# A change to a kernel

A Trainium2 kernel in Tile for eight cores. Each change is traced through the code before it is run; then its result is given, and at the end why.

## The inputs

The reference program's inputs, by name, type and shape, before any split over the cores:

~~~text
L0_attn_x: bfloat16 [8, 512, 128]
L0_ffn_gate_weight: bfloat16 [64, 128]
L0_ffn_e_bias: bfloat16 [64]
L0_ffn_w1: bfloat16 [64, 64, 128]
L0_ffn_w2: bfloat16 [64, 128, 64]
L0_ffn_w3: bfloat16 [64, 64, 128]
L0_ffn_shared_gate: bfloat16 [128, 128]
L0_ffn_shared_up: bfloat16 [128, 128]
L0_ffn_shared_down: bfloat16 [128, 128]
~~~

## The kernel

This version passes the check below.

~~~python
import ml_dtypes
import numpy as np
import concourse.bass as bass
from concourse import mybir
BF = mybir.dt.bfloat16
FP16 = mybir.dt.float16
F32 = mybir.dt.float32
ACT = mybir.ActivationFunctionType
ALU = mybir.AluOpType
AX = mybir.AxisListType
GROUPS = [list(range(8))]
def input_shard_spec():
    a = ("core_a", "core_b", "hbm")
    return {
        "L0_attn_x": (a, None, None),
        "L0_ffn_w1": (a, None, None),
        "L0_ffn_w2": (a, None, None),
        "L0_ffn_w3": (a, None, None),
    }
def kernel(tc, ins, outs):
    nc = tc.nc
    x, gate, ebias = ins["L0_attn_x"], ins["L0_ffn_gate_weight"], ins["L0_ffn_e_bias"]
    w1, w2, w3 = ins["L0_ffn_w1"], ins["L0_ffn_w2"], ins["L0_ffn_w3"]
    sg, su, sd = ins["L0_ffn_shared_gate"], ins["L0_ffn_shared_up"], ins["L0_ffn_shared_down"]
    out = outs[0]
    bf = ml_dtypes.bfloat16
    ident = np.eye(128, dtype=np.float32)
    c = np.arange(896)[None, :]
    ustep = (c - 384 >= np.arange(128)[:, None]).astype(np.float32)
    cb_np = ustep.astype(bf)
    p = np.arange(128)
    tiny = np.broadcast_to(-(np.arange(64) + 1) * 1e-20, (128, 64)).astype(np.float32)
    hmask = (p[:, None] // 8 == np.arange(16)[None, :]).astype(np.float32)
    ca_np = np.concatenate([ident.astype(bf), hmask.view(bf), hmask.astype(bf)], axis=1)
    cf_np = np.concatenate([tiny, ident], axis=1).astype(np.float32)
    lt_np = -(np.arange(9)[None, :] < np.arange(8)[:, None]).astype(np.float32)
    lt_np[:, 8] = 128.5
    ca_d = nc.inline_tensor(ca_np, name="ca_tab")
    cb_d = nc.inline_tensor(cb_np, name="cb_tab")
    cf_d = nc.inline_tensor(cf_np, name="cf_tab")
    lt_d = nc.inline_tensor(lt_np, name="lt_tab")
    wk_d = nc.dram_tensor("wk_dram", [64, 512], BF)
    xh_d = nc.dram_tensor("xh_dram", [16, 512, 8], BF)
    from contextlib import ExitStack
    BANK = 2048
    with ExitStack() as es:
        cp = es.enter_context(tc.sbuf_pool(name="const", bufs=1))
        wp = es.enter_context(tc.sbuf_pool(name="work", bufs=2))
        fb = es.enter_context(tc.sbuf_pool(name="fb", bufs=1))
        pp = es.enter_context(tc.psum_pool(name="pp", bufs=1))
        def ptile(shape, dt, tag, bank, bufs=1):
            return pp.tile(shape, dt, name=tag, tag=tag, offset=bank * BANK, bufs=bufs)
        def rt(shape, dt=F32):
            return ptile(shape, dt, "rt", 7)
        nmh = cp.tile([128, 1], F32, name="nmh")
        nc.gpsimd.memset(nmh[:], -0.5)
        euler = cp.tile([128, 1], F32, name="euler")
        nc.gpsimd.memset(euler[:], float(np.e))
        zero = cp.tile([128, 512], BF, name="zero")
        nc.vector.memset(zero[:], 0.0)
        def warm(n, width=512):
            pz = ptile([128, 512], F32, "po", 6)
            for _ in range(n):
                nc.tensor.matmul(pz[:, 0:width], zero[:, 0:128], zero[:, 0:width], start=True, stop=True)
        ones = cp.tile([128, 1], BF, name="ones")
        nc.gpsimd.memset(ones[:], 1.0)
        mean_w = cp.tile([128, 1], BF, name="mean_w")
        nc.gpsimd.memset(mean_w[:], 1.0 / 512)
        xm = cp.tile([128, 4, 16, 128], BF, name="xm")
        nc.vector.memset(xm[:, 0, 8:16], 0.0)
        nc.vector.memset(xm[:, 1], 0.0)
        nc.gpsimd.memset(xm[:, 2:4], 0.0)
        warm(5)
        ca = cp.tile([128, 176], BF, name="ca")
        nc.scalar.dma_start(out=ca[:], in_=ca_d[:, :])
        x_sb = cp.tile([128, 4, 128], BF, name="x_sb")
        nc.sync.dma_start(out=x_sb[:], in_=x[0].rearrange("(k p) d -> p k d", p=128))
        cf = cp.tile([128, 192], F32, name="cf")
        nc.sync.dma_start(out=cf[:], in_=cf_d[:, :])
        idb = ca[:, 0:128]
        hmb = ca[:, 160:176]
        hm = ca[:, 128:160].bitcast(F32)
        tiny_t, idf = cf[:, 0:64], cf[:, 64:192]
        graw = cp.tile([64, 128], BF, name="graw")
        nc.sync.dma_start(out=graw[:], in_=gate[:, :])
        w13raw = cp.tile([128, 2, 4, 128], BF, name="w13raw")
        w2raw = cp.tile([128, 8, 64], BF, name="w2raw")
        nc.sync.dma_start(out=w13raw[:, 0], in_=w1.rearrange("e f h -> (e f) h").rearrange("(q p) h -> p q h", p=128))
        nc.sync.dma_start(out=w13raw[:, 1], in_=w3.rearrange("e f h -> (e f) h").rearrange("(q p) h -> p q h", p=128))
        nc.sync.dma_start(out=w2raw[:], in_=w2.rearrange("e h f -> h e f"))
        eb_b = cp.tile([128, 64], BF, name="eb_b")
        nc.sync.dma_start(out=eb_b[:], in_=ebias[:].unsqueeze(0).broadcast_to([128, 64]))
        sraw = cp.tile([128, 3, 128], BF, name="sraw")
        nc.sync.dma_start(out=sraw[:, 0], in_=sg[:, :])
        nc.sync.dma_start(out=sraw[:, 1], in_=su[:, :])
        nc.sync.dma_start(out=sraw[:, 2], in_=sd[:, :])
        cb = cp.tile([128, 896], BF, name="cb")
        nc.sync.dma_start(out=cb[:], in_=cb_d[:, 0:896])
        ust = cb[:, 0:896]
        pid = nc.sync.partition_id()
        lt = cp.tile([64, 9], F32, name="lt")
        nc.sync.dma_start(out=lt[:], in_=lt_d[bass.ds(pid, 1), :].broadcast_to([64, 9]))
        xT = cp.tile([128, 512], BF, name="xT")
        pts2 = [ptile([128, 256], BF, "tt", 4, 2) for _ in range(2)]
        for k in range(4):
            nc.tensor.transpose(pts2[k // 2][:, (k % 2) * 128 : (k % 2 + 1) * 128], x_sb[:, k], idb)
        pmu = rt([128, 1])
        for k in range(4):
            nc.tensor.matmul(pmu[:], x_sb[:, k], mean_w[:], start=(k == 0), stop=(k == 3))
        nc.vector.tensor_copy(xT[:, 0:256], pts2[0][:])
        nc.scalar.copy(xT[:, 256:512], pts2[1][:])
        wbc = cp.tile([128, 32, 512], BF, name="wbc")
        xsq = wbc[:, 31]
        nc.scalar.activation(xsq, xT[:], ACT.Square)
        def mask(eng, s, h):
            eng.tensor_scalar(xm[:, s, h], xT[:, s * 128 : (s + 1) * 128], hm[:, h : h + 1], None, ALU.mult)
        for h in list(range(8, 16)) + list(range(8)):
            s0 = 0 if h >= 8 else 1
            nc.sync.dma_start(
                out=xm[8 * h : 8 * h + 8, s0:4, h],
                in_=xT[8 * h : 8 * h + 8, s0 * 128 : 512].rearrange("p (s t) -> p s t", t=128),
            )
        for h in range(2):
            mask(nc.vector, 0, h)
        warm(2)
        musum = cp.tile([128, 1], F32, name="musum")
        muf = cp.tile([128, 16], F32, name="muf")
        mub = cp.tile([128, 2, 16], BF, name="mub")
        nc.vector.tensor_copy(musum[:], pmu[:])
        nc.vector.tensor_scalar(muf[:], hm, musum[:], None, ALU.mult)
        nc.vector.tensor_copy(mub[:, 0], muf[:])
        nc.vector.tensor_tensor(mub[:, 1], muf[:], mub[:, 0], ALU.subtract)
        mu2 = cp.tile([128, 16], BF, name="mu2")
        nc.gpsimd.tensor_tensor(mu2[:], mub[:, 0], mub[:, 0], ALU.mult)
        for h in range(2, 8):
            mask(nc.vector, 0, h)
        scr = wbc[:, 24:30].bitcast(F32).rearrange("p (c a) b -> p c (a b)", a=2)
        sco, prd, slow = scr[:, 0], scr[:, 1], scr[:, 2].rearrange("p (s d) -> p s d", s=4)
        bad = cp.tile([128, 64], BF, name="bad")
        badr = cp.tile([128, 1], BF, name="badr")
        c156 = cp.tile([128, 128], BF, name="c156")
        nc.gpsimd.memset(c156[:], 156.0)
        flag = cp.tile([128, 1], mybir.dt.int32, name="flag")
        nc.gpsimd.memset(slow, 0.0)
        mone = cp.tile([128, 1], F32, name="mone")
        nc.gpsimd.memset(mone[:], -1.0)
        def range_check(pnrm):
            for k in range(4):
                nc.tensor.matmul(pnrm[:, k], xsq[:, k * 128 : (k + 1) * 128], hmb, start=True, stop=False)
                nc.tensor.matmul(pnrm[:, k], c156[:], mu2[:], start=False, stop=True)
            nc.vector.tensor_scalar(bad[:], pnrm.rearrange("p k h -> p (k h)"), 75.0, 0.0, ALU.is_gt, ALU.add, accum_out=badr[:])
        def range_flag():
            pf = rt([128, 1])
            nc.tensor.matmul(pf[:], c156[:], badr[:], start=True, stop=True)
            nc.vector.tensor_copy(flag[:], pf[:])
        def slow_attention():
            rv = nc.gpsimd.value_load(flag[0:1, 0:1], min_val=0, max_val=156 * 128 * 64)
            with tc.If(rv > 0):
                g = nc.gpsimd
                kb = wbc[:, 0:8].rearrange("p a (b d) -> p (a b) d", d=8)
                kc = wbc[:, 8:24].bitcast(F32).rearrange("p (d a) b -> p d (a b)", a=2)
                def tree(v, n, op):
                    while n > 1:
                        n //= 2
                        if op == ALU.add:
                            g.tensor_tensor(v[..., 0:n], v[..., 0:n], v[..., n : 2 * n], ALU.add)
                        else:
                            g.tensor_tensor(v[..., 0:n], v[..., 0:n], v[..., n : 2 * n], ALU.subtract)
                            g.tensor_scalar(v[..., 0:n], v[..., 0:n], 0.0, None, ALU.max)
                            g.tensor_tensor(v[..., 0:n], v[..., 0:n], v[..., n : 2 * n], ALU.add)
                g.dma_start(out=xh_d.rearrange("h (k p) d -> p k h d", p=128)[:, 0], in_=x_sb[:, 0].rearrange("p (h d) -> p h d", d=8))
                for k in range(1, 4):
                    g.dma_start(out=xh_d.rearrange("h (k p) d -> p k h d", p=128)[:, k], in_=x_sb[:, k].rearrange("p (h d) -> p h d", d=8))
                for h in range(16):
                    g.dma_start(out=kb, in_=xh_d[h : h + 1].broadcast_to([128, 512, 8]))
                    km = fb.tile([128, 8], F32, name="km")
                    g.tensor_copy(kc, kb.rearrange("p k d -> p d k"))
                    tree(kc, 512, ALU.add)
                    g.tensor_scalar(km[:], kc[:, :, 0], 1.0 / 512, None, ALU.mult)
                    g.tensor_tensor(kc, kb.rearrange("p k d -> p d k"), km[:].unsqueeze(2).broadcast_to([128, 8, 512]), ALU.subtract)
                    q = fb.tile([128, 8], F32, name="q")
                    o8 = fb.tile([128, 8], F32, name="o8")
                    for s in range(4):
                        g.tensor_tensor(q[:], x_sb[:, s, h * 8 : h * 8 + 8], km[:], ALU.subtract)
                        g.tensor_scalar(sco, kc[:, 0], q[:, 0:1], None, ALU.mult)
                        for d in range(1, 8):
                            g.tensor_scalar(prd, kc[:, d], q[:, d : d + 1], None, ALU.mult)
                            g.tensor_tensor(sco, sco, prd, ALU.add)
                        g.tensor_copy(prd, sco)
                        tree(prd, 512, ALU.max)
                        g.tensor_scalar(sco, sco, prd[:, 0:1], -87.0, ALU.subtract, ALU.max)
                        g.tensor_tensor(sco, euler[:].broadcast_to([128, 512]), sco, ALU.pow)
                        for d in range(8):
                            g.tensor_tensor(prd, sco, kb[:, :, d], ALU.mult)
                            tree(prd, 512, ALU.add)
                            g.tensor_copy(o8[:, d : d + 1], prd[:, 0:1])
                        tree(sco, 512, ALU.add)
                        g.tensor_tensor(sco[:, 0:1], sco[:, 0:1], mone[:], ALU.pow)
                        g.tensor_scalar(slow[:, s, h * 8 : h * 8 + 8], o8[:], sco[:, 0:1], None, ALU.mult)
        V = cp.tile([128, 64, 9], FP16, name="V")
        ck = cp.tile([128, 64], F32, name="ck")
        PE = {mybir.EngineType.PE}
        def prep_values():
            pk2 = rt([128, 2, 4, 16])
            pkey = pk2[:, 0]
            for k in range(4):
                for c in range(2):
                    nc.tensor.matmul(pkey[:, k], xT[:, k * 128 : (k + 1) * 128], mub[:, c], start=(c == 0), stop=(c == 1))
            nc.scalar.activation(ck[:], pkey.rearrange("p k h -> p (k h)"), ACT.Exp, scale=-1.0)
            nc.vector.tensor_copy(V[:, :, 8], ck[:])
            nc.vector.tensor_tensor(
                V[:, :, 0:8],
                x_sb[:].rearrange("p k (h d) -> p (k h) d", d=8),
                ck[:].unsqueeze(2).broadcast_to([128, 64, 8]),
                ALU.mult,
            )
            range_check(pk2[:, 1])
        wmine = cp.tile([128, 3, 512], BF, name="wmine")
        wall = cp.tile([128, 8, 3, 512], BF, name="wall")
        sT = cp.tile([128, 3, 128], BF, name="sT")
        gT = cp.tile([128, 64], F32, name="gT")
        ebp = cp.tile([128, 64], F32, name="ebp")
        def prep_weights():
            for m in range(3):
                ptw = rt([128, 512], BF)
                for q in range(4):
                    src = w13raw[:, m, q] if m < 2 else w2raw[:].rearrange("p e f -> p (e f)")[:, q * 128 : (q + 1) * 128]
                    nc.tensor.transpose(ptw[:, q * 128 : (q + 1) * 128], src, idb)
                    if q == 1:
                        yield
                nc.vector.tensor_copy(wmine[:, m], ptw[:])
                yield
            pts = rt([128, 512], BF)
            for m in range(3):
                nc.tensor.transpose(pts[:, m * 128 : (m + 1) * 128], sraw[:, m], idb)
            nc.tensor.transpose(pts[:, 384:448], graw[:], idb[0:64, 0:64])
            yield
            nc.vector.tensor_copy(sT[:], pts[:, 0:384].rearrange("p (a b) -> p a b", a=3))
            nc.vector.tensor_copy(gT[:], pts[:, 384:448])
            nc.vector.tensor_scalar(ebp[:], eb_b[:], 0.5, None, ALU.add)
            yield
            with tc.collective(replica_groups=GROUPS, shared_outs=[wall[:]], sems=1) as cc:
                (recv,) = cc.sems
                cc.remote_dma_broadcast_einops(
                    wall[:].rearrange("p r m f -> p r (m f)"),
                    wmine[:].rearrange("p m f -> p (m f)"),
                    remote_sem=recv,
                    repeat="R p f -> S p R f",
                )
                yield
                cc.wait_inc(recv, 16, acquire=[wall[:]])
            yield
        x1 = cp.tile([128, 4, 128], F32, name="x1")
        x1T = cp.tile([128, 512], BF, name="x1T")
        Msel = cp.tile([128, 4, 64], BF, name="Msel")
        wTs = cp.tile([64, 512], F32, name="wTs")
        estash = cp.tile([128, 6, 16, 128], BF, name="estash")
        stash_ix = {(1, 0): 0, (2, 0): 1, (3, 0): 2, (2, 1): 3, (3, 1): 4, (3, 2): 5}
        def ln_stats(src):
            st = wp.tile([128, 6], F32, name="st")
            nc.vector.bn_stats(st[:], src)
            mv = wp.tile([128, 2], F32, name="mv", bufs=3)
            nc.vector.bn_aggr(mv[:], st[:])
            ve = wp.tile([128, 1], F32, name="ve")
            rs = wp.tile([128, 1], F32, name="rs", bufs=3)
            nc.gpsimd.tensor_scalar(ve[:], mv[:, 1:2], 1.0, 1e-5, ALU.mult, ALU.add)
            nc.gpsimd.tensor_tensor(rs[:], ve[:], nmh[:], ALU.pow)
            return mv, rs
        def layernorm(dst, src):
            mv, rs = ln_stats(src)
            nc.vector.tensor_scalar(dst, src, mv[:, 0:1], rs[:], ALU.subtract, ALU.mult)
        units = [(s_, h0, nh) for s_, nh in ((0, 2), (1, 2), (2, 4), (3, 8)) for h0 in range(0, 16, nh)]
        def scores(s, h0, nh):
            nk = 4 - s
            w = nh * 128
            ps = ptile([128, 1024], F32, "S", 0, 2)
            for jj in range(nk):
                for c in range(0, w, 512):
                    c1 = min(w, c + 512)
                    nc.tensor.matmul(
                        ps[:, jj * w + c : jj * w + c1],
                        xT[:, (s + jj) * 128 : (s + jj + 1) * 128],
                        xm[:, s, h0 : h0 + nh].rearrange("p h t -> p (h t)")[:, c:c1],
                        start=True,
                        stop=True,
                    )
            es_t = wp.tile([128, 1024], BF, name="es_t", bufs=5)
            nc.scalar.activation(es_t[:, 0 : nk * w], ps[:, 0 : nk * w], ACT.Exp)
            return es_t
        def keep_transposed(s, h0, nh, es_t):
            nk = 4 - s
            if nk == 1:
                return
            ptt = ptile([128, nk - 1, nh, 128], BF, "tt", 4, 2)
            for jj in range(1, nk):
                for i in range(nh):
                    nc.tensor.transpose(ptt[:, jj - 1, i], es_t[:, (jj * nh + i) * 128 : (jj * nh + i + 1) * 128], idb)
            i0 = stash_ix[(s + 1, s)]
            nc.vector.tensor_copy(estash[:, i0 : i0 + nk - 1, h0 : h0 + nh], ptt[:])
        def pv(s, h0, nh, es_t, po):
            for i in range(nh):
                h = h0 + i
                for j in range(4):
                    lhs = (
                        es_t[:, ((j - s) * nh + i) * 128 : ((j - s) * nh + i + 1) * 128]
                        if j >= s
                        else estash[:, stash_ix[(s, j)], h]
                    )
                    nc.tensor.matmul(po[:, h], lhs, V[:, j * 16 + h], start=(j == 0), stop=(j == 3))
        def route(s, po):
            rc = wp.tile([128, 16], F32, name="rc")
            nc.vector.reciprocal(rc[:], po[:, :, 8])
            att = wp.tile([128, 128], F32, name="att")
            nc.vector.tensor_tensor(
                att[:].rearrange("p (h d) -> p h d", d=8),
                po[:, :, 0:8],
                rc[:].unsqueeze(2).broadcast_to([128, 16, 8]),
                ALU.mult,
            )
            nc.vector.copy_predicated(att[:], flag[:].broadcast_to([128, 128]), slow[:, s])
            yield 0
            ys = wp.tile([128, 128], F32, name="ys", bufs=3)
            nc.vector.tensor_tensor(ys[:], att[:], x_sb[:, s], ALU.add)
            mv, rs = ln_stats(ys[:])
            yield 1
            nc.vector.tensor_scalar(x1[:, s], ys[:], mv[:, 0:1], rs[:], ALU.subtract, ALU.mult)
            yield 2
            p1 = ptile([128, 128], F32, "po", 6) if s == 3 else rt([128, 128])
            nc.tensor.transpose(p1[:], x1[:, s], idf)
            yield 3
            x1Tf = wp.tile([128, 128], F32, name="x1Tf")
            if s >= 2:
                nc.scalar.copy(x1Tf[:], p1[:])
                nc.scalar.copy(x1T[:, s * 128 : (s + 1) * 128], p1[:])
            else:
                nc.vector.tensor_copy(x1Tf[:], p1[:])
                nc.gpsimd.tensor_copy(x1T[:, s * 128 : (s + 1) * 128], x1Tf[:])
            yield 4
            pl = rt([128, 64])
            nc.tensor.matmul(pl[:], x1Tf[:], gT[:], start=True, stop=True)
            th = wp.tile([128, 64], F32, name="th", bufs=3)
            nc.scalar.activation(th[:], pl[:], ACT.Tanh, scale=0.5)
            sc = wp.tile([128, 64], F32, name="sc", bufs=3)
            nc.gpsimd.tensor_scalar(sc[:], th[:], 0.5, 0.5, ALU.mult, ALU.add)
            yield 5
            sfc = wp.tile([128, 64], F32, name="sfc")
            nc.vector.scalar_tensor_tensor(sfc[:], th[:], 0.5, ebp[:], ALU.mult, ALU.add)
            m8 = wp.tile([128, 8, 8], F32, name="m8")
            for gidx in range(8):
                nc.vector.max(m8[:, gidx], sfc[:, gidx * 8 : (gidx + 1) * 8])
            gs = wp.tile([128, 8], F32, name="gs")
            nc.vector.tensor_tensor(gs[:], m8[:, :, 0], m8[:, :, 1], ALU.add)
            gm = wp.tile([128, 8], F32, name="gm")
            nc.vector.max(gm[:], gs[:])
            yield 6
            tmp = wp.tile([128, 64], F32, name="tmp", bufs=3)
            nc.vector.scalar_tensor_tensor(
                tmp[:].rearrange("p (a b) -> p a b", b=8),
                gs[:].unsqueeze(2).broadcast_to([128, 8, 8]),
                gm[:, 3:4],
                sfc[:].rearrange("p (a b) -> p a b", b=8),
                ALU.is_ge,
                ALU.mult,
            )
            nc.vector.tensor_tensor(tmp[:], tmp[:], tiny_t, ALU.add)
            t8 = wp.tile([128, 8], F32, name="t8", bufs=3)
            nc.vector.max(t8[:], tmp[:])
            nc.vector.tensor_scalar(Msel[:, s], tmp[:], t8[:, 7:8], None, ALU.is_ge)
            yield 7
            wu = wp.tile([128, 64], F32, name="wu", bufs=3)
            den = wp.tile([128, 1], F32, name="den")
            nc.vector.scalar_tensor_tensor(wu[:], tmp[:], t8[:, 7:8], sc[:], ALU.is_ge, ALU.mult, accum_out=den[:])
            nc.vector.tensor_scalar(den[:], den[:], 1e-20, 0.4, ALU.add, ALU.mult)
            nc.vector.reciprocal(den[:], den[:])
            (nc.gpsimd if s == 0 else nc.vector).tensor_scalar(wu[:], wu[:], den[:], None, ALU.mult)
            yield 8
            pw = rt([64, 128])
            nc.tensor.transpose(pw[:], wu[:], idf)
            yield 9
            nc.scalar.copy(wTs[:, s * 128 : (s + 1) * 128], pw[:])
            yield 10
        prs = cp.tile([128, 17, 2, 512], BF, name="prs")
        def wtile(j, m):
            return sT[:, m] if j == 32 else wall[:, j // 4, m, (j % 4) * 128 : (j % 4 + 1) * 128]
        ffn_units = [(q, t) for t in range(2) for q in range(17)]
        gu = {}
        def ffn_mm(k, fill=0):
            q, t = ffn_units[k]
            tok = slice(256 * t, 256 * t + 256)
            n = 2 if q < 16 else 1
            pair = []
            for m in range(2):
                pm = ptile([128, 2, 256], F32, "G", 4, 2) if m == 0 else ptile([128, 2, 256], F32, "U", 0, 4)
                for _ in range(fill):
                    nc.tensor.matmul(pm[:].rearrange("p a b -> p (a b)"), zero[:, 0:128], zero[:], start=True, stop=True)
                for i in range(n):
                    nc.tensor.matmul(pm[:, i], wtile(2 * q + i, m), x1T[:, tok], start=True, stop=True)
                pair.append(pm)
            gu[k] = pair
        def ffn_act(k, pool):
            q, t = ffn_units[k]
            tok = slice(256 * t, 256 * t + 256)
            n = 2 if q < 16 else 1
            pg, pu = gu.pop(k)
            sl = wp.tile([128, 2, 256], BF, name="sl", bufs=4)
            nc.scalar.activation(sl[:, 0:n], pg[:, 0:n], ACT.Silu)
            if pool:
                ub = wp.tile([128, 2, 256], BF, name="ub", bufs=3)
                nc.scalar.copy(ub[:, 0:n], pu[:, 0:n])
                nc.gpsimd.tensor_tensor(prs[:, q, 0:n, tok], ub[:, 0:n], sl[:, 0:n], ALU.mult)
            else:
                nc.vector.tensor_tensor(prs[:, q, 0:n, tok], pu[:, 0:n], sl[:, 0:n], ALU.mult)
        pws = prep_weights()
        R = {}
        pre = {10: [0], 11: [0], 18: [1], 19: [1], 22: [2]}
        plan = {8: [0], 10: [0], 11: [0], 12: [0], 13: [0], 14: [0], 16: [1], 18: [1], 19: [1], 20: [2], 21: [1], 22: [3, 2]}
        mixed = {mybir.EngineType.PE, mybir.EngineType.Activation, mybir.EngineType.DVE, mybir.EngineType.Pool}
        with tc.manual_schedule(engines=mixed):
            ets = {0: scores(*units[0])}
            prep_values()
            ets[1] = scores(*units[1])
            warm(2)
            po = {}
            for n in range(len(units) + 1):
                if n == 1:
                    range_flag()
                if n == 4:
                    slow_attention()
                for b in pre.get(n, []):
                    next(R[b])
                if n + 2 < len(units):
                    ets[n + 2] = scores(*units[n + 2])
                if n < 1:
                    warm(1)
                if n < len(units):
                    keep_transposed(*units[n], ets[n])
                if n >= 21:
                    ffn_mm(n - 21, 1)
                if n > 0:
                    u = units[n - 1]
                    if u[1] == 0:
                        po[u[0]] = ptile([128, 16, 9], F32, "po", 6)
                    pv(*u, ets.pop(n - 1), po[u[0]])
                    if n == len(units) or units[n][0] != u[0]:
                        R[u[0]] = route(u[0], po[u[0]])
                        next(R[u[0]])
                for b in plan.get(n, []):
                    next(R[b])
                if 2 <= n < 11 or n == 20:
                    next(pws)
            ffn_act(0, True)
            ffn_mm(2, 1)
            next(R[1])
            next(R[2])
            next(R[2])
            ffn_act(1, True)
            ffn_mm(3, 1)
            next(R[3])
            next(R[3])
            next(R[3])
            next(R[3])
            ffn_act(2, True)
            next(R[2])
            next(R[2])
            ffn_mm(4, 1)
            ffn_act(3, True)
            ffn_mm(5, 1)
            next(R[3])
            next(R[3])
            pn = ptile([64, 1], F32, "po", 6)
            for s in range(4):
                nc.tensor.matmul(pn[:], Msel[:, s], ones[:], start=(s == 0), stop=(s == 3))
            cmine = cp.tile([64, 1], F32, name="cmine")
            nc.vector.tensor_copy(cmine[:], pn[:])
            call = cp.tile([64, 9, 1], F32, name="call")
            nc.gpsimd.memset(call[:, 8], 1.0)
            with tc.collective(replica_groups=GROUPS, shared_outs=[call[:, 0:8]], sems=1) as cc:
                (recv,) = cc.sems
                cc.remote_dma_broadcast_einops(call[:, 0:8], cmine[:], remote_sem=recv, repeat="R p f -> S p R f")
                pc = ptile([64, 512], F32, "po", 6)
                for s in range(4):
                    nc.tensor.matmul(pc[:], Msel[:, s], ust[:, 384 - 128 * s : 896 - 128 * s], start=(s == 0), stop=(s == 3))
                ffn_act(4, True)
                for b in (1, 2, 3):
                    next(R[b])
                for b in range(4):
                    next(R[b])
                    next(R[b])
                ffn_act(5, False)
                ffn_mm(6, 1)
                ffn_mm(7)
                cc.wait_inc(recv, 16, acquire=[call[:, 0:8]])
            cl = cp.tile([64, 9], F32, name="cl")
            thr = cp.tile([64, 1], F32, name="thr")
            nc.vector.scalar_tensor_tensor(
                cl[:], call[:].rearrange("p r f -> p (r f)"), 1.0, lt[:], ALU.mult, ALU.mult, accum_out=thr[:]
            )
            wk = cp.tile([64, 512], BF, name="wk")
            nc.vector.scalar_tensor_tensor(wk[:], pc[:], thr[:], wTs[:], ALU.is_le, ALU.mult)
            nc.sync.dma_start(out=wk_d[:, :], in_=wk[:])
            for t in range(2):
                for q0, q1 in ((0, 3), (3, 8), (8, 16)):
                    for h in range(2):
                        nc.sync.dma_start(
                            out=wbc[64 * h : 64 * h + 64, 2 * q0 : 2 * q1, 256 * t : 256 * t + 256],
                            in_=wk_d[4 * q0 : 4 * q1, 256 * t : 256 * t + 256]
                            .rearrange("(j e) t -> e j t", e=2)[h]
                            .unsqueeze(0)
                            .broadcast_to([64, 2 * (q1 - q0), 256]),
                        )
            fin = cp.tile([128, 4, 128], BF, name="fin")
            every = cp.tile([128, 4, 8, 128], BF, name="every")
            pwts = {}
            def weigh(q, t, pool):
                pw_ = wp.tile([128, 2, 256], BF, name="pwp" if pool else "pwt", bufs=5 if pool else 13)
                tok = slice(256 * t, 256 * t + 256)
                (nc.gpsimd if pool else nc.vector).tensor_tensor(pw_[:], prs[:, q, :, tok], wbc[:, 2 * q : 2 * q + 2, tok], ALU.mult)
                pwts[q, t] = pw_
            def open_acc(n):
                acc = ptile([128, 2, 128], F32, "pacc", 6, 2)
                w = n * 128
                nc.tensor.matmul(
                    acc[:].rearrange("p a b -> p (a b)")[:, 0:w], zero[:, 0:128], zero[:, 0:w], start=True, stop=False, skip_group_check=True
                )
                return acc
            def ffn_out(q, t, blocks, acc, last=False):
                for i in range(2 if q < 16 else 1):
                    for n, s in enumerate(blocks):
                        lhs = pwts[q, t][:, i, s * 128 : (s + 1) * 128] if q < 16 else prs[:, 16, 0, 256 * t + s * 128 : 256 * t + (s + 1) * 128]
                        nc.tensor.matmul(acc[:, n], lhs, wtile(2 * q + i, 2), start=False, stop=last, skip_group_check=True)
            def finish(acc, blocks):
                k = len(blocks)
                y2 = wp.tile([128, 2, 128], F32, name="y2")
                nc.vector.tensor_tensor(y2[:, 0:k], acc[:, 0:k], x1[:, blocks[0] : blocks[0] + k], ALU.add)
                stats = [ln_stats(y2[:, i]) for i in range(k)]
                for i, (mv, rs) in enumerate(stats):
                    nc.vector.tensor_scalar(fin[:, blocks[i]], y2[:, i], mv[:, 0:1], rs[:], ALU.subtract, ALU.mult)
            def send(cc, b, sem):
                cc.remote_dma_broadcast_einops(every[:, b], fin[:, b], remote_sem=sem, repeat="R p f -> S p R f")
            def store(b):
                nc.sync.dma_start(out=out.rearrange("r (k p) d -> k p r d", p=128)[b], in_=every[:, b])
            order = [16] + list(range(16))
            on_pool = lambda q: q % 4 == 3
            acc0 = None
            m = 0
            for k in range(6, 34):
                if k + 2 < 34:
                    ffn_mm(k + 2)
                ffn_act(k, k % 4 == 1)
                if k >= 14:
                    if m < 16:
                        weigh(m, 0, on_pool(m))
                    if acc0 is None:
                        acc0 = open_acc(2)
                    if k == 20:
                        ffn_out(16, 0, (0, 1), acc0)
                    if m >= 3 and m - 3 < 16:
                        ffn_out(m - 3, 0, (0, 1), acc0, m - 3 == 15)
                    m += 1
            finish(acc0, (0, 1))
            for q in (3, 7, 11, 15):
                weigh(q, 1, True)
            acc2 = open_acc(1)
            ffn_out(16, 1, (0,), acc2)
            with tc.collective(replica_groups=GROUPS, shared_outs=[every[:, 0:2]], sems=1) as cc:
                (recv,) = cc.sems
                send(cc, 0, recv)
                send(cc, 1, recv)
                for q in range(16):
                    if not on_pool(q):
                        weigh(q, 1, False)
                    ffn_out(q, 1, (0,), acc2, q == 15)
                cc.wait_inc(recv, 32, acquire=[every[:, 0:2]])
            store(0)
            store(1)
            acc3 = open_acc(1)
            with tc.collective(replica_groups=GROUPS, shared_outs=[every[:, 2], every[:, 3]], sems=2) as cc:
                recv2, recv3 = cc.sems
                finish(acc2, (2,))
                for q in order:
                    ffn_out(q, 1, (1,), acc3, q == 15)
                send(cc, 2, recv2)
                finish(acc3, (3,))
                send(cc, 3, recv3)
                cc.wait_inc(recv2, 16, acquire=[every[:, 2]])
                store(2)
                cc.wait_inc(recv3, 16, acquire=[every[:, 3]])
            store(3)
~~~

## The check

Each version is built for the chip and then run in the instruction-level simulator with its race detector on. The run must end, and the outputs must be finite and agree with the reference within bounds. A version can fail by a data race, a semaphore race, a deadlock, NaN or inf, wrong values, a read of memory that it has not written, or a refusal by the build. The simulator fills memory that was never written with NaN and refuses most reads of bytes that still belong to an earlier tile. Tile gives a tile its slot at its first write; tiles of one tag take their slots in the order in which the code first writes them, while other ready work may be reordered; a deadlock over slots is found when the kernel is built. The race detector takes semaphore waits and drains, with what follows from them, as order. Queue order serves between TensorE's matmuls and transposes, except in the row-tile case below; on another engine it does not order a compute instruction's write after an earlier compute instruction's read, whatever the distance. It also counts as data races, when nothing orders them, two engines on one PSUM bank and 32-partition quadrant, reads included; two matmuls from different row tiles of one tiling mode into one bank and quadrant; and two Pool instructions in which different Q7 cores both read or both write the same 16 partitions, the cores being counted from each operand's start partition. A wait on an engine's compute instruction covers its earlier compute instructions. Most reads of SBUF or PSUM bytes last written under another tensor's name are refused, padding included.

## Change 1, to the kernel above

~~~diff
--- before.py
+++ after.py
@@ -51,7 +51,8 @@
         def ptile(shape, dt, tag, bank, bufs=1):
             return pp.tile(shape, dt, name=tag, tag=tag, offset=bank * BANK, bufs=bufs)
         def rt(shape, dt=F32):
-            return ptile(shape, dt, "rt", 7)
+            return ptile(shape, dt, f"rt{flip[0]}", 7 - flip[0])
+        flip = [0]
         nmh = cp.tile([128, 1], F32, name="nmh")
         nc.gpsimd.memset(nmh[:], -0.5)
         euler = cp.tile([128, 1], F32, name="euler")
@@ -148,7 +149,7 @@
             for k in range(4):
                 nc.tensor.matmul(pnrm[:, k], xsq[:, k * 128 : (k + 1) * 128], hmb, start=True, stop=False)
                 nc.tensor.matmul(pnrm[:, k], c156[:], mu2[:], start=False, stop=True)
-            nc.vector.tensor_scalar(bad[:], pnrm.rearrange("p k h -> p (k h)"), 75.0, 0.0, ALU.is_gt, ALU.add, accum_out=badr[:])
+            nc.vector.tensor_scalar(bad[:], pnrm[:].rearrange("p k h -> p (k h)"), 75.0, 0.0, ALU.is_gt, ALU.add, accum_out=badr[:])
         def range_flag():
             pf = rt([128, 1])
             nc.tensor.matmul(pf[:], c156[:], badr[:], start=True, stop=True)
@@ -201,12 +202,12 @@
         ck = cp.tile([128, 64], F32, name="ck")
         PE = {mybir.EngineType.PE}
         def prep_values():
-            pk2 = rt([128, 2, 4, 16])
-            pkey = pk2[:, 0]
+            pkey = rt([128, 4, 16])
             for k in range(4):
                 for c in range(2):
                     nc.tensor.matmul(pkey[:, k], xT[:, k * 128 : (k + 1) * 128], mub[:, c], start=(c == 0), stop=(c == 1))
-            nc.scalar.activation(ck[:], pkey.rearrange("p k h -> p (k h)"), ACT.Exp, scale=-1.0)
+            pnrm = rt([128, 4, 16])
+            nc.scalar.activation(ck[:], pkey[:].rearrange("p k h -> p (k h)"), ACT.Exp, scale=-1.0)
             nc.vector.tensor_copy(V[:, :, 8], ck[:])
             nc.vector.tensor_tensor(
                 V[:, :, 0:8],
@@ -214,7 +215,7 @@
                 ck[:].unsqueeze(2).broadcast_to([128, 64, 8]),
                 ALU.mult,
             )
-            range_check(pk2[:, 1])
+            range_check(pnrm)
         wmine = cp.tile([128, 3, 512], BF, name="wmine")
         wall = cp.tile([128, 8, 3, 512], BF, name="wall")
         sT = cp.tile([128, 3, 128], BF, name="sT")
@@ -325,16 +326,12 @@
             yield 1
             nc.vector.tensor_scalar(x1[:, s], ys[:], mv[:, 0:1], rs[:], ALU.subtract, ALU.mult)
             yield 2
-            p1 = ptile([128, 128], F32, "po", 6) if s == 3 else rt([128, 128])
+            p1 = rt([128, 128])
             nc.tensor.transpose(p1[:], x1[:, s], idf)
             yield 3
             x1Tf = wp.tile([128, 128], F32, name="x1Tf")
-            if s >= 2:
-                nc.scalar.copy(x1Tf[:], p1[:])
-                nc.scalar.copy(x1T[:, s * 128 : (s + 1) * 128], p1[:])
-            else:
-                nc.vector.tensor_copy(x1Tf[:], p1[:])
-                nc.gpsimd.tensor_copy(x1T[:, s * 128 : (s + 1) * 128], x1Tf[:])
+            nc.scalar.copy(x1Tf[:], p1[:])
+            nc.scalar.copy(x1T[:, s * 128 : (s + 1) * 128], p1[:])
             yield 4
             pl = rt([128, 64])
             nc.tensor.matmul(pl[:], x1Tf[:], gT[:], start=True, stop=True)
@@ -412,14 +409,13 @@
                 nc.vector.tensor_tensor(prs[:, q, 0:n, tok], pu[:, 0:n], sl[:, 0:n], ALU.mult)
         pws = prep_weights()
         R = {}
-        pre = {10: [0], 11: [0], 18: [1], 19: [1], 22: [2]}
-        plan = {8: [0], 10: [0], 11: [0], 12: [0], 13: [0], 14: [0], 16: [1], 18: [1], 19: [1], 20: [2], 21: [1], 22: [3, 2]}
+        pre = {}
+        plan = {8: [0], 9: [0], 10: [0, 0], 11: [0], 12: [0], 13: [0], 14: [0], 16: [1], 17: [1], 18: [1, 1], 19: [1], 20: [2, 1], 21: [2, 1], 22: [3, 2]}
         mixed = {mybir.EngineType.PE, mybir.EngineType.Activation, mybir.EngineType.DVE, mybir.EngineType.Pool}
         with tc.manual_schedule(engines=mixed):
             ets = {0: scores(*units[0])}
+            ets[1] = scores(*units[1])
             prep_values()
-            ets[1] = scores(*units[1])
-            warm(2)
             po = {}
             for n in range(len(units) + 1):
                 if n == 1:
@@ -430,8 +426,6 @@
                     next(R[b])
                 if n + 2 < len(units):
                     ets[n + 2] = scores(*units[n + 2])
-                if n < 1:
-                    warm(1)
                 if n < len(units):
                     keep_transposed(*units[n], ets[n])
                 if n >= 21:
@@ -439,7 +433,8 @@
                 if n > 0:
                     u = units[n - 1]
                     if u[1] == 0:
-                        po[u[0]] = ptile([128, 16, 9], F32, "po", 6)
+                        flip[0] = u[0] % 2
+                        po[u[0]] = ptile([128, 16, 9], F32, f"po{flip[0]}", 6 + flip[0])
                     pv(*u, ets.pop(n - 1), po[u[0]])
                     if n == len(units) or units[n][0] != u[0]:
                         R[u[0]] = route(u[0], po[u[0]])
@@ -450,8 +445,6 @@
                     next(pws)
             ffn_act(0, True)
             ffn_mm(2, 1)
-            next(R[1])
-            next(R[2])
             next(R[2])
             ffn_act(1, True)
             ffn_mm(3, 1)
~~~

### Trace

**Step 1. The diff, hunk by hunk.**
- `rt` uses tag `f"rt{flip[0]}"` at bank `7 - flip[0]`, so `rt0` is in bank 7 and `rt1` in bank 6. `flip = [0]` is set before the first call.
- `range_check` takes a tile and slices it with `pnrm[:]`.
- `prep_values` splits `pk2` into `pkey` and `pnrm`, both `rt([128, 4, 16])`.
- In `route`, `p1` always uses `rt`, and both copies of it always run on ScalarE.
- `pre` becomes empty and `plan` changes. `scores(*units[1])` moves ahead of `prep_values`, and `warm` calls are removed.
- Each query block sets `flip[0] = u[0] % 2` and puts `po` in bank `6 + flip[0]` under tag `po0` or `po1`.
- After `ffn_mm(2, 1)`, one `next(R[1])` and one `next(R[2])` are removed.
- Unchanged fixed tags: `"po"` in bank 6 (`warm`, `pn`, `pc`) and `"pacc"` from bank 6 with two slots (banks 6 and 7).

**Step 2. `flip`, `pnrm` and `prep_values`.** Is `flip` bound before use? `rt` is first called for `pmu`, after `flip = [0]`.

`pkey` and `pnrm` share tag `rt0` with one slot. `pnrm` is first written in `range_check`, after the Exp that reads `pkey` in code order. PE waits for that Exp, whose inputs come from earlier matmuls. This closes. Each tile takes 64 fp32 per partition, well within a bank.

**Step 3. Operands of the moved copies.** `nc.scalar.copy(x1Tf[:], p1[:])` reads PSUM on ScalarE and writes SBUF, which the Trainium skill allows. The Pool copy that was dropped read only `x1Tf`, and `x1T` keeps a writer for every `s`. Legal.

**Step 4. When `flip` changes.** The units are s=0: 0–7, s=1: 8–15, s=2: 16–19, s=3: 20–21. `pv` handles unit n-1.
- n=1: flip 0, `po0` in bank 6.
- n=9: flip 1, `po1` in bank 7.
- n=17: flip 0, `po0` in bank 6.
- n=21: flip 1, `po1` in bank 7.

Nothing assigns `flip` after n=21, so every later `rt` call yields tag `rt1` in bank 6.

**Step 5. n=9, `po1` against `pts`.** `prep_weights` yields twice for each of three `m`, at n=2..7. The n=8 call writes `pts`, which is `rt0` in bank 7. At n=9 `pv` writes `po1` in bank 7 before `next(pws)` issues the copies out of `pts`. Can this lock?

PE waits for the DVE copies into `sT` and `gT`. Ahead of them on DVE stand the `keep_transposed` copy of unit 9, whose transposes precede `pv` on PE, and R[0]'s `x1` write, which needs statistics only. None of these needs n=9's `pv`. PE stalls and then resumes, so there is no cycle.

**Step 6. Bank 6 and bank 7 during the loop.** R[0]'s `p1` at n=10 is `rt1` in bank 6. `po[0]` was last read at n=8, before `yield 0`. R[1]'s `p1` at n=18 is `rt0` in bank 7, and `po[1]` was last read at n=16. R[2]'s `p1` at n=22 is `rt1` in bank 6, and `po[2]` was last read at n=20. These close.

**Step 7. Generator counts.** R[0]: creation and plan 8 reach yields 0 and 1; n=9 gives 2; n=10 gives 3 and 4; n=11..14 give 5 to 8.

R[1]: n=16 gives 0 and 1; 17 gives 2; 18 gives 3 and 4; 19 gives 5; 20 gives 6; 21 gives 7. The removed `next(R[1])` is thus made up.

R[2]: creation at n=20 gives 0; plans 20, 21 and 22 give 1, 2 and 3. After the loop the one kept call gives 4, and the later pair gives 5 and 6. In the old version `pre[22]` played the part that plan 21 plays now, and two post-loop calls followed, so the pair ended at 7. The new count is one short.

**Step 8. What the missing step costs.** `nc.vector.tensor_scalar(Msel[:, s], ...)` lies between yields 6 and 7. `pn` and `pc` read `Msel[:, s]` for all four s while R[2] stands at yield 6, so `Msel[:, 2]` is unwritten there. `for b in (1, 2, 3)` then moves R[2] to 7, after the `pn` and `pc` matmuls in code order. The last two calls give 8 and 9, so the copy to `wTs[:, 256:384]` is never issued, yet `wk` reads `wTs[:]` whole. Those are reads of unwritten bytes, if the simulation is reached.

**Step 9. `pc` against `pw`.** In the second collective, `pc = ptile([64, 512], F32, "po", 6)` takes bank 6 at its first matmul. Its only reader is `nc.vector.scalar_tensor_tensor(wk[:], pc[:], thr[:], wTs[:], ...)`, after the collective. Between them `for b in range(4)` runs `pw = rt([64, 128])` and `nc.tensor.transpose(pw[:], wu[:], idf)`.

Where does that `pw` lie? By step 4 flip is 1, hence tag `rt1`, bank `7 - 1` = 6. In the old version it was bank 7, clear of `pc`. `pc` at 512 fp32 fills all 2 KiB, so the two overlap whatever the tags.

Following the waits:
- The PE list is in code order under `manual_schedule` with PE among its engines: `pc`'s four matmuls first, then R[0]'s transpose into `pw`.
- That transpose needs bank 6 free, which needs `wk` to have read `pc`.
- `wk` reads `wTs[:, 0:128]`, written by `nc.scalar.copy(wTs[:, s * 128 : ...], pw[:])`, which needs the transpose.

The ring is `pw` → release of `pc` → `wk` → `wTs` → `pw`. Could `pw` be placed first? Its first write stands after `pc`'s matmuls on the ordered PE queue, so no. A different slot does not exist either: `rt1` has one buffer at a fixed offset. The ring holds on every schedule.

**Step 10. Remaining places.** `pn` in bank 6 follows R[3]'s and R[2]'s `pl`, whose Tanh reads precede it. The removed `warm` calls only wrote PSUM scratch and have no readers. `pacc` is reached after the ring.

**Step 11. Weighing.** Two faults stand. R[2] is one call short, leaving `Msel[:, 2]` and part of `wTs` unwritten when read, which would show in simulation. The slot cycle on bank 6 between `pc` and `pw` is certain, and slot deadlocks are found when the kernel is built, before any simulated read. The forecast is therefore a deadlock at the build. The remaining doubt is whether the unwritten `Msel` slice is reported sooner.

Verdict before the run: it deadlocks (chance of passing: 2 in 100).

### Result

The version deadlocked.

~~~text
concourse.bass_interp.DeadlockException: Deadlock detected!
Tile rt1_10662 (needed by I-10663, InstMatmult from kernel.py::375) is waiting for a slot of tag 'rt1' (without tag= or offset=, a tile's tag is its name) of pool 'pp' (bufs=1); live tiles on the bytes of that tag's free slots: po_10634.
Tile wu_10668 (needed by I-10670, InstTensorScalarPtr from kernel.py::369) is waiting for a slot of tag 'wu' (without tag= or offset=, a tile's tag is its name) of pool 'work' (bufs=3); all of that tag's slots are held by wu_10208, wu_10644, wu_10656.
If the tiles on a line above must be live at the same time, raise bufs= for their tag or give some of them another tag.
If tiles on the same bytes must be live at the same time, give one of them other bytes, for example with offset= or a larger ring window.
Core 0, ins I-10664, InstTensorCopy from kernel.py::377 deadlocked waiting for instruction I-10663, InstMatmult from kernel.py::375 to complete in instruction I-10664
Core 0, ins I-10666, InstMatmult from kernel.py::375 deadlocked waiting for instruction I-10663, InstMatmult from kernel.py::375 to start in instruction I-10666
Core 0, ins I-10667, InstTensorCopy from kernel.py::377 deadlocked waiting for instruction I-10666, InstMatmult from kernel.py::375 to complete in instruction I-10667
Core 0, ins I-10667, InstTensorCopy from kernel.py::377 deadlocked waiting for instruction I-10664, InstTensorCopy from kernel.py::377 to start in instruction I-10667
Core 0, ins I-10671, InstTensorScalarPtr from kernel.py::370 deadlocked waiting for instruction I-10670, InstTensorScalarPtr from kernel.py::369 to complete in instruction I-10671
Core 0, ins I-10672, InstReciprocal from kernel.py::371 deadlocked waiting for instruction I-10671, InstTensorScalarPtr from kernel.py::370 to complete in instruction I-10672
[cut]
~~~

## Trying a fix

Step 9 found this: `rt1_10662`, needed by transpose I-10663, is `pw`; `po_10634` is likely `pc`; the `wu_10668` line follows from it. `flip[0] = 0` before `pn` moves `pw` to bank 7. The hidden shortfall of steps 7 and 8 needs one `next(R[2])` back.

~~~diff
--- before.py
+++ after.py
@@ -447,4 +447,5 @@
             ffn_mm(2, 1)
             next(R[2])
+            next(R[2])
             ffn_act(1, True)
             ffn_mm(3, 1)
@@ -461,4 +462,5 @@
             next(R[3])
             next(R[3])
+            flip[0] = 0
             pn = ptile([64, 1], F32, "po", 6)
             for s in range(4):
~~~

Each `pw` takes tag `rt0` in bank 7, where `po[3]` was read long before, so `pc` can live in bank 6 until `wk`. R[2] stands at yield 7 before `pn` and ends at 10, so `Msel` and `wTs` are whole. The fourth `wu` waits only for R[0]'s transpose, which no longer waits for `wk`. The remaining risk is a race in the altered loop that the build failure hid; it looks small. Chance of passing: 90 in 100.

The patched version passed the check.

The run confirms that the two edits together pass; neither ran alone, and the patched version was not run on a chip. The patch cures the fault for the check: `pw` no longer needs the bytes of `pc`, and no order is added beyond what the tiles need. The change keeps its alternating banks in the loop; only the bank of the later `pw` tiles moves. Placing `pn` and `pc` in bank 7 under a tag of their own would also keep them clear of `pw`; that was not run.

## Why change 1 failed

The rule, from the message and the code, is that a tile at a fixed offset waits for the last use of earlier tiles on its bytes, whatever their tags. That last use must not depend on the new tile. Before the change, `rt` always lay in bank 7, clear of `pc` in bank 6.

The second fault has its own rule: each generator must be stepped past its write before a reader outside it is issued. The old calls brought R[2] to yield 7 before `pn`.

On a chip. The build stops while the instructions are being ordered, so no program exists and nothing reaches a chip.

The trace in hindsight. Step 9 decided it, and steps 4 and 7, which hold on a recount, supplied the bank and the missing call. The shortfall of step 8 never showed in a run of its own, since the build stopped first; the patched version restores the call, so its pass does not test that fault alone. The trace did not foresee the line on tag `wu`, a consequence of the same stall. The result settles step 11's doubt about which fault is met first.

To carry over. When a PSUM tile's bank is chosen by a variable, find its value at each call, also after its last assignment. Where the tile shares bytes with an earlier one, check that no last use of the earlier tile depends on the new one. When steps of generators are moved between plans, recount each generator to its last call.
